# A change to a kernel

A Trainium2 kernel in Tile for eight cores. Each change is traced through the code before it is run; then its result is given, and at the end why.

## The inputs

From the reference program:

~~~python
kernel_name = 'mk_seq_postln_d1_jaxref_r8_44db34'
~~~

The reference program's inputs, by name, type and shape, before any split over the cores:

~~~text
L0_attn_hidden_states: bfloat16 [2, 1024, 512]
L0_attn_up_w: bfloat16 [128, 512]
L0_attn_gate_w: bfloat16 [128, 512]
L0_attn_local_point: bfloat16 [128]
L0_attn_local_approx_output: bfloat16 [512, 128]
L0_attn_fuse_weight: bfloat16 [512, 128, 6]
L0_attn_discount_factor: bfloat16 [6]
L0_attn_ffn_gate_w: bfloat16 [1248, 512]
L0_attn_ffn_up_w: bfloat16 [1248, 512]
L0_attn_ffn_down_w: bfloat16 [512, 1248]
L0_ffn_c1_w: bfloat16 [16, 512]
L0_ffn_c2_w: bfloat16 [1792, 16]
L0_ffn_w1: bfloat16 [1792, 512]
L0_ffn_w2t: bfloat16 [1792, 512]
~~~

## The kernel

This version passes the check below.

~~~python
import concourse.bass as bass
from concourse import mybir
from concourse.masks import make_identity
from concourse.replica_groups import get_dma_mask_from_physical, logical_to_physical_core_id
from concourse.libnrt import PhysicalAddress
BF = mybir.dt.bfloat16
F32 = mybir.dt.float32
ACT = mybir.ActivationFunctionType
OP = mybir.AluOpType
AX = mybir.AxisListType
ENG = mybir.EngineType
def input_shard_spec():
    return {"L0_attn_hidden_states": (None, ("core_a", "core_b", "hbm"), None)}
def kernel(tc, ins, outs):
    nc = tc.nc
    out = outs[0]
    H, S, F, G, I = 512, 128, 1248, 6, 1792
    NB = 14
    CH = NB * 32
    hs = ins["L0_attn_hidden_states"]
    gw, uw, lp = ins["L0_attn_gate_w"], ins["L0_attn_up_w"], ins["L0_attn_local_point"]
    lao, fuse, disc = ins["L0_attn_local_approx_output"], ins["L0_attn_fuse_weight"], ins["L0_attn_discount_factor"]
    fg, fu, fd = ins["L0_attn_ffn_gate_w"], ins["L0_attn_ffn_up_w"], ins["L0_attn_ffn_down_w"]
    c1, c2, w1, w2 = ins["L0_ffn_c1_w"], ins["L0_ffn_c2_w"], ins["L0_ffn_w1"], ins["L0_ffn_w2t"]
    with (
        tc.sbuf_pool(name="const", bufs=1) as cp,
        tc.sbuf_pool(name="work", bufs=3) as wp,
        tc.sbuf_pool(name="small", bufs=4) as sp,
        tc.psum_pool(name="acc", bufs=2) as accp,
        tc.psum_pool(name="mm", bufs=2) as mmp,
        tc.psum_pool(name="pi", bufs=1) as pip,
        tc.psum_pool(name="res", bufs=1) as resp,
        tc.psum_pool(name="tp", bufs=2) as tpp,
        tc.manual_schedule(engines={ENG.PE, ENG.SP, ENG.DVE, ENG.Activation, ENG.Pool}),
    ):
        def ct(shape, name, dt=BF):
            return cp.tile(shape, dt, name=name)
        xT = ct([128, 4, 256], "xT")
        gwn, uwn = ct([128, H], "gwn"), ct([128, H], "uwn")
        gwT, uwT = ct([128, 4, S], "gwT"), ct([128, 4, S], "uwT")
        laoT = ct([128, H], "laoT")
        fgT, fuT = ct([128, 4, F], "fgT"), ct([128, 4, F], "fuT")
        fdT = ct([128, 10, H], "fdT")
        c1T = ct([128, 4, 16], "c1T")
        c2n, c2x, c2T = ct([128, NB * 16], "c2n"), ct([128, NB, 32], "c2x"), ct([128, CH], "c2T")
        w1T, w2n = ct([128, 4, I], "w1T"), ct([128, 14, H], "w2n")
        zrs, zs = [ct([128, 4, 32], f"zr{t}") for t in range(2)], [ct([128, 128], f"z{t}") for t in range(2)]
        fun, fuT6 = ct([128, 4, S, G], "fun"), ct([128, G, H], "fuT6")
        xns = [ct([128, H], f"xn{t}") for t in range(2)]
        lpb, dcb = ct([128, 1], "lpb"), ct([128, G], "dcb")
        ident, wz = ct([128, 128], "ident"), ct([128, 512], "wz")
        T, L = nc.sync.dma_start_transpose, nc.sync.dma_start
        nc.vector.memset(wz[:], 0.0)
        L(out=xns[0][:], in_=hs[0, :, :])
        nc.scalar.dma_start(out=xns[1][:], in_=hs[1, :, :])
        L(out=gwn[:], in_=gw[:, :])
        nc.scalar.dma_start(out=uwn[:], in_=uw[:, :])
        nc.gpsimd.dma_start(out=lpb[:], in_=lp.rearrange("(p o) -> p o", o=1))
        nc.gpsimd.dma_start(out=dcb[:], in_=disc[:].unsqueeze(0).to_broadcast([128, G]))
        make_identity(nc, ident[:])
        base, nd, e6 = ct([128, G], "base", F32), ct([128, G], "nd", F32), ct([128, G], "e6", F32)
        nc.gpsimd.memset(base[:], 2.718281828459045)
        fuv = fuse.rearrange("(j p) s g -> p j s g", p=128)
        def paced(dst, first, src, after):
            nc.gpsimd.tensor_copy(out=first, in_=after)
            nc.gpsimd.dma_start(out=dst, in_=src)
        def paced_fuse(i, after):
            paced(fun[:, i], fun[0:1, i, 0, 0:1], fuv[:, i], after)
        paced_fuse(0, xns[1][0:1, 0:1])
        nc.gpsimd.tensor_scalar(out=nd[:], in0=dcb[:], scalar1=-1.0, scalar2=None, op0=OP.mult)
        nc.gpsimd.tensor_tensor(out=e6[:], in0=base[:], in1=nd[:], op=OP.pow)
        lpf, eps = ct([128, 1], "lpf", F32), ct([128, 1], "eps", F32)
        nc.vector.memset(eps[:], 1e-5)
        warm = [sp.tile([128, 1], F32, name="warm") for _ in range(2)]
        nc.scalar.activation(out=warm[0][:], in_=eps[:], func=ACT.Silu)
        FP = ((0, 256), (256, 512), (512, 768), (768, 1024), (1024, F))
        for i, (f0, f1) in enumerate(FP):
            T(out=fgT[:, :, f0:f1], in_=fg[f0:f1, :])
            T(out=fuT[:, :, f0:f1], in_=fu[f0:f1, :])
        FUSE_AFTER = (fun[0:1, 0, 0, 0:1], fgT[0:1, 0, FP[2][0]:FP[2][0] + 1], fgT[0:1, 0, FP[3][0]:FP[3][0] + 1])
        for i, after in enumerate(FUSE_AFTER):
            paced_fuse(i + 1, after)
        nc.gpsimd.memset(c2x[:], 0.0)
        for t in range(2):
            nc.gpsimd.memset(zrs[t][:], 0.0)
        T(out=fdT[:, 0:6, :], in_=fd[:, 0:768])
        T(out=fdT[:, 6:10, :], in_=fd[:, F - 512:F])
        T(out=laoT[:], in_=lao[:, :])
        w2v = w2.rearrange("(j p) d -> p j d", p=128)
        paced(c2n[:], c2n[0:1, 0:1], c2.rearrange("(p j) r -> p (j r)", p=128), fdT[0:1, 0, 0:1])
        paced(w2n[:, 0:2, :], w2n[0:1, 0, 0:1], w2v[:, 0:2, :], fdT[0:1, 1, 0:1])
        T(out=c1T[:], in_=c1[:, :])
        for a, b in ((0, 2), (2, 3), (3, 4)):
            T(out=w1T[:, :, a * CH:b * CH], in_=w1[a * CH:b * CH, :])
        for j0, j1 in ((2, 3), (3, 4), (4, 6), (6, 7), (7, 8), (8, 9)):
            L(out=w2n[:, j0:j1, :], in_=w2v[:, j0:j1, :])
        def mm(o, l, r, start=True, stop=True):
            nc.tensor.matmul(o, lhsT=l, rhs=r, start=start, stop=stop)
        def ptile():
            return tpp.tile([128, 1024], BF, name="pt", tag="tp")
        def mtile(name, pool=mmp):
            return pool.tile([128, 512], F32, name=name, tag="t")
        def transpose4(dst, src, np_, w, eng):
            pt = ptile()
            for j in range(4):
                nc.tensor.transpose(pt[0:w, j * np_:(j + 1) * np_], src(j), ident[0:np_, 0:np_])
            eng(out=dst, in_=pt[0:w, 0:4 * np_])
        vcopy, acopy = nc.vector.tensor_copy, nc.scalar.copy
        accs = [accp.tile([128, 512], F32, name="acc", tag="acc") for _ in range(2)]
        racc = resp.tile([128, 512], F32, name="racc")
        for i in range(4):
            mm((racc, *accs)[i % 3][:], wz[:, 0:128], wz[:], True, i < 1)
        def first_t(dst, src, pool, tag):
            for j, copy in ((0, vcopy), (2, acopy)):
                pt = pool.tile([128, 1024], BF, name="pt", tag=tag)
                for i in range(2):
                    nc.tensor.transpose(pt[:, i * 128:(i + 1) * 128], src[:, (j + i) * 128:(j + i + 1) * 128], ident[:])
                copy(out=dst[:, j:j + 2, :], in_=pt[:, 0:256].rearrange("p (j s) -> p j s", j=2))
        first_t(xT[:, :, 0:128], xns[0], tpp, "tp")
        first_t(xT[:, :, 128:256], xns[1], mmp, "t")
        first_t(gwT, gwn, tpp, "tp")
        first_t(uwT, uwn, mmp, "t")
        vcopy(out=lpf[:], in_=lpb[:])
        tm = ct([128, 7, 256], "tm")
        ps = tpp.tile([128, 2, 256], F32, name="ps", tag="tp")
        for i, w in enumerate((gwT, uwT)):
            for k in range(4):
                mm(ps[:, i, :], w[:, k, :], xT[:, k, :], k == 0, k == 3)
        d, d2, dk = ct([128, 256], "d", F32), ct([128, 256], "d2", F32), ct([128, 256], "dk", F32)
        nc.vector.tensor_scalar(out=d[:], in0=ps[:, 0, :], scalar1=lpf[:], scalar2=None, op0=OP.subtract)
        prev = ct([128, 256], "q0", F32)
        nc.vector.tensor_tensor(out=prev[:], in0=ps[:, 1, :], in1=d[:], op=OP.mult)
        acopy(out=tm[:, 6, :], in_=ps[:, 1, :])
        qs = [prev]
        def power(m):
            if m == 0:
                nc.vector.tensor_tensor(out=d2[:], in0=d[:], in1=d[:], op=OP.mult)
                nc.vector.scalar_tensor_tensor(out=dk[:], in0=d2[:], scalar=6.25, in1=d[:], op0=OP.is_le, op1=OP.mult)
            else:
                qs.append(ct([128, 256], f"q{m}", F32))
                nc.vector.tensor_tensor(out=qs[m][:], in0=qs[m - 1][:], in1=(dk if m == 4 else d)[:], op=OP.mult)
        def term(m):
            nc.scalar.activation(out=tm[:, m, :], in_=qs[m][:], func=ACT.Copy, scale=e6[:, m:m + 1])
        act = ct([128, 10, 256], "act")
        def ffn_pair(i, mid=None):
            fs = (2 * i, 2 * i + 1)
            pg, pu = mtile("pg"), mtile("pu", pip)
            for p, w in ((pg, fgT), (pu, fuT)):
                if p is pu and mid is not None:
                    fuse_t(mid)
                for j, f in enumerate(fs):
                    f0 = f * 128 if f < 6 else F - (10 - f) * 128
                    for k in range(4):
                        mm(p[:, j * 256:(j + 1) * 256], w[:, k, f0:f0 + 128], xT[:, k, :], k == 0, k == 3)
            sg = wp.tile([128, 512], F32, name="sg")
            nc.scalar.activation(out=sg[:], in_=pg[:], func=ACT.Silu)
            nc.vector.tensor_tensor(out=act[:, 2 * i:2 * i + 2, :].rearrange("p f t -> p (f t)"), in0=sg[:], in1=pu[:], op=OP.mult)
            if i == 3:
                nc.vector.memset(act[0:32, 6, :], 0.0)
            for f in fs:
                if 0 < f <= G:
                    term(f - 1)
                if f < G:
                    power(f)
        def fuse_t(j):
            pt = ptile()
            for g in range(G):
                nc.tensor.transpose(pt[:, g * 128:(g + 1) * 128], fun[:, j, :, g], ident[:])
            (acopy if j % 2 else vcopy)(out=fuT6[:, :, j * 128:(j + 1) * 128], in_=pt[:, 0:768].rearrange("p (g h) -> p g h", g=G))
        for i in range(5):
            ffn_pair(i, i - 1 if i > 1 else None)
            if i == 0:
                fuse_t(0)
            if i == 3:
                acopy(out=accs[0][:], in_=xns[0][:])
        nc.scalar.activation(out=warm[1][:], in_=eps[:], func=ACT.Abs_reciprocal_sqrt)
        acopy(out=accs[1][:], in_=xns[1][:])
        def c2_weights():
            nc.vector.tensor_copy(out=c2x[:, :, 0:16], in_=c2n[:].rearrange("p (j r) -> p j r", r=16))
            nc.vector.transpose(out=c2T[:].rearrange("r (p j) -> r j p", p=32), in_=c2x[:])
        def s_part(t, m0, m1):
            acc, tok = accs[t], slice(t * 128, (t + 1) * 128)
            for m in range(m0, m1):
                mm(acc[:], tm[:, m, tok], laoT[:] if m == 6 else fuT6[:, m, :], False, t == 0 and m == 6)
        def down(t, f0, f1):
            acc, tok = accs[t], slice(t * 128, (t + 1) * 128)
            for f in range(f0, f1):
                mm(acc[:], act[:, f, tok], fdT[:, f, :], False, t == 1 and f == 9)
        def ln_stats(acc):
            st = sp.tile([128, 1, 6], F32, name="st")
            nc.vector.bn_stats(out=st[:, 0, :], in_=acc[:])
            return ln_aggr(st)
        def ln_aggr(st):
            mv, rs = sp.tile([128, 2], F32, name="mv"), sp.tile([128, 1], F32, name="rs")
            nc.vector.bn_aggr(out=mv[:], in_=st[:])
            nc.scalar.activation(out=rs[:], in_=mv[:, 1:2], func=ACT.Abs_reciprocal_sqrt, bias=eps[:])
            return mv, rs
        def negate(mv):
            neg = sp.tile([128, 1], F32, name="neg")
            nc.vector.tensor_scalar(out=neg[:], in0=mv[:, 0:1], scalar1=-1.0, scalar2=None, op0=OP.mult)
            return neg
        def ln_norm(dst, src, rs, neg, pool_nm=False):
            nm = sp.tile([128, 1], F32, name="nm")
            if pool_nm:
                nc.gpsimd.tensor_tensor(out=nm[:], in0=neg[:], in1=rs[:], op=OP.mult)
            else:
                nc.scalar.activation(out=nm[:], in_=neg[:], func=ACT.Copy, scale=rs[:])
            nc.scalar.activation(out=dst, in_=src, func=ACT.Identity, scale=rs[:], bias=nm[:])
        xls = [ct([128, H], f"xl{t}") for t in range(2)]
        xlTs = [ct([128, 4, 128], f"xlT{t}") for t in range(2)]
        def xl_t(t):
            if t == 0:
                for j, copy in ((0, vcopy), (2, acopy)):
                    pt = ptile()
                    for i in range(2):
                        nc.tensor.transpose(pt[:, i * 128:(i + 1) * 128], xls[t][:, (j + i) * 128:(j + i + 1) * 128], ident[:])
                    copy(out=xlTs[t][:, j:j + 2, :].rearrange("p k t -> p (k t)"), in_=pt[:, 0:256])
                return
            transpose4(xlTs[t][:].rearrange("p k t -> p (k t)"), lambda k: xls[t][:, k * 128:(k + 1) * 128], 128, 128, acopy)
        def zmm(t):
            pz = tpp.tile([128, 512], F32, name="pz", tag="tp")
            for k in range(4):
                mm(pz[:, 0:16], xlTs[t][:, k, :], c1T[:, k, :], k == 0, k == 3)
            acopy(out=zrs[t][:, :, 0:16], in_=pz[:, 0:16].unsqueeze(1).to_broadcast([128, 4, 16]))
        def z_t(t):
            pt = ptile()
            nc.tensor.transpose(pt[:, 0:128], zrs[t][:].rearrange("p g r -> p (g r)"), ident[:])
            acopy(out=zs[t][:], in_=pt[:, 0:128])
        SEG = ((0, 3), (3, 7), (7, 10), (10, 14))
        hms = [ct([128, I], f"hm{t}") for t in range(2)]
        hmTs = [ct([128, 14, 128], f"hmT{t}") for t in range(2)]
        hrs = [ct([128, I], f"hr{t}") for t in range(2)]
        def ph(t, c, mids={}):
            cs = slice(c * CH, (c + 1) * CH)
            p = mtile("ph")
            for k in range(4):
                if k in mids:
                    mids[k]()
                mm(p[:, 0:CH], xlTs[t][:, k, :], w1T[:, k, cs], k == 0, k == 3)
            return lambda: nc.scalar.activation(out=hrs[t][:, cs], in_=p[:, 0:CH], func=ACT.Relu)
        def pis(t):
            ps = [p.tile([128, 512], F32, name="pi", tag=tag) for p, tag in
                  ((tpp, "tp"), (tpp, "tp"), (pip, "t"), (accp, "acc"))]
            for g, p in enumerate(ps):
                rows = slice(32 * g, 32 * g + 32)
                nc.tensor.matmul(p[:, 0:CH], lhsT=zs[t][rows, :], rhs=c2T[rows, :], start=True, stop=True,
                                 tile_position=(32 * g, 0))
            return [p[:, 0:CH].rearrange("p (b i) -> p b i", i=32) for p in ps]
        def bmax(pv):
            bm = sp.tile([128, NB], F32, name="bm")
            nc.vector.tensor_reduce(out=bm[:], in_=pv, axis=AX.X, op=OP.max)
            return bm
        def ge(pv, bm=None):
            bm = bm or bmax(pv)
            mk = wp.tile([128, CH], BF, name="mk")
            nc.vector.tensor_tensor(out=mk[:].rearrange("p (b i) -> p b i", i=32), in0=pv,
                                    in1=bm[:].unsqueeze(2).to_broadcast([128, NB, 32]), op=OP.is_ge)
            return mk
        def mask(t, c, mk, eng=nc.gpsimd):
            cs = slice(c * CH, (c + 1) * CH)
            eng.tensor_tensor(out=hms[t][:, cs], in0=hrs[t][:, cs], in1=mk[:], op=OP.mult)
        accs2 = []
        def hm_t(t, j0, j1):
            return T(out=hmTs[t][:, j0:j1, :], in_=hms[t][:, j0 * 128:j1 * 128])
        CUT = (0, 384, 512)
        def acc2(t, pools):
            accs2.append([p.tile([128, CUT[h + 1] - CUT[h]], F32, name="acc2", tag=tag)[:] if p else racc[:, 0:CUT[1]]
                          for h, (p, tag) in enumerate(pools)])
        def down2(t, j0, j1, halves=(0, 1)):
            for h in halves:
                acc, c0, c1 = accs2[t][h], CUT[h], CUT[h + 1]
                for j in range(j0, j1):
                    mm(acc, hmTs[t][:, j, :], w2n[:, j, c0:c1], j == 0 and (t, h) != (1, 0), j == 13)
                    if j == 0 and t and h:
                        mm(acc, xlTs[t][:, 3, :], ident[:], False, False)
        ys = ct([128, 2, H], "ys")
        def ln2(t, st, srcs):
            mv, rs = sp.tile([128, 2], F32, name="mv"), sp.tile([128, 1], F32, name="rs")
            nc.vector.bn_aggr(out=mv[:], in_=st[:])
            nc.scalar.activation(out=rs[:], in_=mv[:, 1:2], func=ACT.Abs_reciprocal_sqrt, bias=eps[:])
            diff = wp.tile([128, 512 - CUT[1]], F32, name="diff")
            nc.vector.tensor_scalar(out=diff[:], in0=srcs[1], scalar1=mv[:, 0:1], scalar2=None, op0=OP.subtract)
            nc.vector.tensor_scalar(out=ys[:, t, 0:CUT[1]], in0=srcs[0], scalar1=mv[:, 0:1], scalar2=rs[:],
                                    op0=OP.subtract, op1=OP.mult)
            nc.scalar.activation(out=ys[:, t, CUT[1]:512], in_=diff[:], func=ACT.Copy, scale=rs[:])
        s_part(0, 0, 6)
        down(0, 0, 6)
        s_part(1, 0, 2)
        down(0, 6, 10)
        s_part(0, 6, 7)
        mv, rs = ln_stats(accs[0])
        ln_norm(xls[0][:], accs[0][:], rs, negate(mv))
        s_part(1, 2, 7)
        down(1, 0, 3)
        down(1, 3, 5)
        xl_t(0)
        c2_weights()
        down(1, 5, 8)
        zmm(0)
        down(1, 8, 10)
        z_t(0)
        st = sp.tile([128, 1, 6], F32, name="st")
        nc.vector.bn_stats(out=st[:, 0, :], in_=accs[1][:])
        pvs = []
        relu = ph(0, 0, {2: lambda: pvs.extend(pis(0))})
        mv, rs = ln_aggr(st)
        bm = bmax(pvs[0])
        neg = negate(mv)
        mk = ge(pvs[0], bm)
        relu()
        ln_norm(xls[1][:], accs[1][:], rs, neg, pool_nm=True)
        mask(0, 0, mk)
        ph(0, 1)()
        PIECES = (((1,), (3, 5), (4, 7), (2,), (6,)), ((1,), (2, 4), (3, 5), (7,), (6,)))
        lands = [[ct([128, len(ranks), H], f"land{t}{ranks[0]}") for ranks in PIECES[t]] for t in range(2)]
        bm1 = bmax(pvs[1])
        mask(0, 1, ge(pvs[1], bm1))
        bm2 = bmax(pvs[2])
        hm_t(0, *SEG[0])
        hm_t(0, *SEG[1])
        bm3 = bmax(pvs[3])
        mk = ge(pvs[2], bm2)
        ph(0, 2, {3: lambda: xl_t(1)})()
        mask(0, 2, mk)
        hm_t(0, *SEG[2])
        mk = ge(pvs[3], bm3)
        relu = ph(0, 3, {3: lambda: zmm(1)})
        pvs = []
        relu1 = ph(1, 0, {1: lambda: z_t(1), 3: lambda: pvs.extend(pis(1))})
        relu()
        nc.scalar.dma_start(out=w2n[:, 9:14, :], in_=w2v[:, 9:14, :])
        mask(0, 3, mk)
        hm_t(0, *SEG[3])
        relu1()
        acc2(0, ((accp, "acc"), (tpp, "tp")))
        bm0, bm1 = bmax(pvs[0]), bmax(pvs[1])
        mask(1, 0, ge(pvs[0], bm0))
        ph(1, 1)()
        mask(1, 1, ge(pvs[1], bm1))
        bm2 = bmax(pvs[2])
        ph(1, 2)()
        bm3 = bmax(pvs[3])
        hm_t(1, *SEG[0])
        hm_t(1, *SEG[1])
        nc.gpsimd.remote_dma_hostgen_rebase()
        ph(1, 3)()
        mk2, mk3 = ge(pvs[2], bm2), ge(pvs[3], bm3)
        acopy(out=racc[:, 0:CUT[1]], in_=xls[1][:, 0:CUT[1]])
        mask(1, 2, mk2, nc.vector)
        mask(1, 3, mk3, nc.vector)
        last = hm_t(1, 7, 14)
        flat = [e for es in lands for e in es]
        for i, e in enumerate(flat[:-1]):
            t, j = (1, 3) if i == len(flat) - 2 else (0, SEG[i % 4][0])
            nc.gpsimd.tensor_copy(out=e[:, 0, 0:1], in_=hmTs[t][:, j, 0:1])
        mark = nc.gpsimd.memset(flat[-1][:, 0, 0:1], 0.0)
        tc.add_manual_dep(mark.ins, last.ins.name, mybir.DependencyInfo(
            mybir.DependencyClass.Sync, mybir.DependencyReason.DATA), reason="no remote write beside a transposing load")
        down2(0, *SEG[0])
        down2(0, *SEG[1])
        for h in range(2):
            down2(0, SEG[2][0], SEG[3][1], halves=[h])
        y0 = [wp.tile([128, CUT[h + 1] - CUT[h]], F32, name=f"y{h}") for h in range(2)]
        for h, y in enumerate(y0):
            nc.vector.tensor_tensor(out=y[:], in0=accs2[0][h], in1=xls[0][:, CUT[h]:CUT[h + 1]], op=OP.add)
        st2 = sp.tile([128, 2, 6], F32, name="st2")
        for h, y in enumerate(y0):
            nc.vector.bn_stats(out=st2[:, h, :], in_=y[:])
        ln2(0, st2, [y[:] for y in y0])
        acc2(1, ((None, None), (pip, "t")))
        down2(1, *SEG[0])
        down2(1, *SEG[1])
        st2 = sp.tile([128, 2, 6], F32, name="st2")
        for h in range(2):
            down2(1, SEG[2][0], SEG[3][1], halves=[h])
            stats = nc.vector.bn_stats(out=st2[:, h, :], in_=accs2[1][h])
            if h == 0:
                y = wp.tile([128, CUT[1]], F32, name="y0")
                copy = acopy(out=y[:], in_=accs2[1][0])
                tc.add_manual_dep(copy.ins, stats.ins.name, mybir.DependencyInfo(
                    mybir.DependencyClass.Sync, mybir.DependencyReason.DATA), reason="one reader of a PSUM bank at a time")
        ln2(1, st2, (y[:], accs2[1][1]))
        flat = [e[:] for e in flat]
        with tc.collective(replica_groups=[list(range(8))], shared_outs=flat, sems=len(flat)) as cc:
            for t in range(2):
                ov = out[t, :, :].rearrange("(r p) d -> p r d", p=128)
                for arm in tc.SwitchCoreId([ENG.Pool, ENG.SP], n=128):
                    rank = arm.logical % 8
                    first = arm.logical - rank
                    dst = logical_to_physical_core_id(first)
                    masks = {r: get_dma_mask_from_physical(logical_to_physical_core_id(first + r), dst) for r in range(1, 8)}
                    pieces = list(zip(lands[t], cc.sems[t * len(PIECES[0]):], PIECES[t]))
                    if rank == 0:
                        nc.gpsimd.dma_start(out=ov[:, 0, :], in_=ys[:, t, :])
                        if t == 0:
                            cc.wait_entry_barrier(synchronizes=flat)
                        for e, sem, ranks in pieces:
                            cc.wait_inc(sem, sum(masks[r].bit_count() for r in ranks), acquire=[e[:]])
                            step = ranks[-1] - ranks[0] or 1
                            nc.sync.dma_start(out=ov[:, ranks[0]:ranks[-1] + 1:step, :], in_=e[:])
                    else:
                        pa = PhysicalAddress.from_phys(dst, node_id=arm.node_id_4)
                        assert pa.rid == arm.pa.rid
                        (e, sem, ranks), = [piece for piece in pieces if rank in piece[2]]
                        cc.remote_dma(e[:, ranks.index(rank), :], ys[:, t, :], remote_sem=sem, pid=pa.pnc,
                                      routing_id=pa.rid, dma_engine_mask=masks[rank])
~~~

## The check

Each version is built for the chip and then run in the instruction-level simulator with its race detector on. The run must end, and the outputs must be finite and agree with the reference within bounds. A version can fail by a data race, a semaphore race, a deadlock, NaN or inf, wrong values, a read of memory that it has not written, or a refusal by the build. The simulator fills memory that was never written with NaN and refuses most reads of bytes that still belong to an earlier tile. Tile gives a tile its slot at its first write; tiles of one tag take their slots in the order in which the code first writes them, while other ready work may be reordered; a deadlock over slots is found when the kernel is built. The race detector takes semaphore waits and drains, with what follows from them, as order. Queue order serves between TensorE's matmuls and transposes, except in the row-tile case below; on another engine it does not order a compute instruction's write after an earlier compute instruction's read, whatever the distance. It also counts as data races, when nothing orders them, two engines on one PSUM bank and 32-partition quadrant, reads included; two matmuls from different row tiles of one tiling mode into one bank and quadrant; and two Pool instructions in which different Q7 cores both read or both write the same 16 partitions, the cores being counted from each operand's start partition. A wait on an engine's compute instruction covers its earlier compute instructions. Most reads of SBUF or PSUM bytes last written under another tensor's name are refused, padding included.

## Change 1, to the kernel above

~~~diff
--- before.py
+++ after.py
@@ -381,7 +381,8 @@
                     mybir.DependencyClass.Sync, mybir.DependencyReason.DATA), reason="one reader of a PSUM bank at a time")
         ln2(1, st2, (y[:], accs2[1][1]))
         flat = [e[:] for e in flat]
-        with tc.collective(replica_groups=[list(range(8))], shared_outs=flat, sems=len(flat)) as cc:
+        with tc.collective(replica_groups=[list(range(8))], shared_outs=flat, sems=len(flat) - 2) as cc:
+            sems = [cc.sems[:5], [cc.sems[0], *cc.sems[5:], cc.sems[4]]]
             for t in range(2):
                 ov = out[t, :, :].rearrange("(r p) d -> p r d", p=128)
                 for arm in tc.SwitchCoreId([ENG.Pool, ENG.SP], n=128):
@@ -389,7 +390,7 @@
                     first = arm.logical - rank
                     dst = logical_to_physical_core_id(first)
                     masks = {r: get_dma_mask_from_physical(logical_to_physical_core_id(first + r), dst) for r in range(1, 8)}
-                    pieces = list(zip(lands[t], cc.sems[t * len(PIECES[0]):], PIECES[t]))
+                    pieces = list(zip(lands[t], sems[t], PIECES[t]))
                     if rank == 0:
                         nc.gpsimd.dma_start(out=ov[:, 0, :], in_=ys[:, t, :])
                         if t == 0:
~~~

### Trace

1. The hunks in order.
 - Hunk 1, first line: `sems=len(flat)` becomes `sems=len(flat) - 2`. `PIECES` has five entries per `t`, so `flat` has 10 and the collective now holds 8 semaphores.
 - Hunk 1, second line: `sems = [cc.sems[:5], [cc.sems[0], *cc.sems[5:], cc.sems[4]]]`, a new Python list of handles.
 - Hunk 2: `zip(lands[t], cc.sems[t * len(PIECES[0]):], PIECES[t])` becomes `zip(lands[t], sems[t], PIECES[t])`.
 - No tile, pool tag, PSUM bank, shape or landing buffer changes.

2. Do the counts still fit? With s0..s7, `sems[0]` is s0,s1,s2,s3,s4. `sems[1]` is s0, then s5,s6,s7, then s4. Both have length 5, so `zip` drops no piece, and no index exceeds 7. This closes.

3. Mapping by hand.
 - t=0: (1,)→s0, (3,5)→s1, (4,7)→s2, (2,)→s3, (6,)→s4.
 - t=1: (1,)→s0, (2,4)→s5, (3,5)→s6, (7,)→s7, (6,)→s4.
 Two semaphores now serve two messages each: s0 for both sends of rank 1, s4 for both sends of rank 6. Before the change, t=1 began at index 5 and every piece had its own. Landing tiles stay distinct: `land01` and `land11` for rank 1, `land06` and `land16` for rank 6.

4. Does sender and receiver agreement survive? Both sides take their semaphore from the same `pieces` list; a sender picks `rank in piece[2]`. Rank 1 therefore sends `ys[:, 0, :]` with `remote_sem` s0 and later `ys[:, 1, :]` with s0. Rank 0 waits on s0 in both trips. Total increments on s0 are 2·b1, where b1 is `masks[1].bit_count()`, and the two waits ask for b1 each. If `wait_inc` asks for a further b1 each time, as its name suggests, the totals balance and no hang follows. The body of `wait_inc` is not printed; an absolute threshold would be worse, since the second wait would already be met by the first message.

5. Which increments can meet the first wait on s0? Rank 0's SP runs `cc.wait_inc(sem, ..., acquire=[e[:]])` with e = `land01`, threshold b1. Is the t=1 send held until that wait has passed?
 On rank 1 the instructions are `cc.remote_dma(e[:, ...], ys[:, t, :], remote_sem=sem, ...)` for t=0 and then t=1. The second needs `ys[:, 1, :]`, written by `ln2(1, ...)`. That is local work on rank 1, and the collective stands after it in the code. No line returns an acknowledgement from rank 0 to rank 1 between the two sends. The call `cc.wait_entry_barrier` stands only at `if t == 0`, ahead of rank 0's first waits. The sender has no wait for the landing of its first message in the printed lines.

6. Could order among the DMA engines rescue this? Both sends use `dma_engine_mask=masks[rank]`, the same engines. The Trainium skill's DMA page says each engine's semaphore write lands after that engine's own earlier writes, but nothing orders DMAs across engines. With b1 above 1, one engine can post its t=0 and t=1 increments while another has not finished its t=0 part; s0 then reaches b1 with part of `land01` still missing. That page names exactly this hazard: two DMAs in flight on one semaphore can satisfy the first count by increments of the second, and it asks for one semaphore per in-flight slot. The value of `masks[1]` is not printed; if it had one bit, the increments would arrive in that engine's order, but the printed code sums bit counts, so several engines are provided for.

7. The same trace for s4: the threshold is b6, the two messages come from rank 6, and again no return path separates them. The rank 0 wait for `land06` is last in t=0, so SP may reach it after the t=1 message of rank 6 has begun arriving, which makes the mixture easy to reach.

8. Are the two-rank pieces a similar fault? s1 counts ranks 3 and 5 and waits for the sum of both masks, so every contribution is needed before the wait passes. s2, s5 and s6 work the same way, while s3 and s7 have one sender and one message. These close.

9. Landing-tile hazards: each message has its own tile, and SP reads it after its wait, so no overwrite is introduced. The consequence of steps 5 to 7 is an early read of `land01` or `land06`, downstream of the ambiguous wait.

10. Weighing: sizes, totals and indices hold, so a build refusal or hang is unlikely. The fault is that the t=0 waits on s0 and s4 can be met by t=1 increments that nothing orders after those waits. A data race on the landing tile is the consequence, and wrong values would need unlucky timing. The forecast is a semaphore race; the remaining doubt is an unseen order inside the collective's helpers.

Verdict before the run: it fails with a semaphore race (chance of passing: 14 in 100).

### Result

The version failed with a semaphore race.

~~~text
concourse.bass_interp.WorkerRaceCondition: Worker process crashed during simulation: 1 (exit code 1)
Worker 1 raised bass_rust.SemaphoreRace: SP (I-5134) waits for semaphore $101 collective_0_88 >= 16, which can be met by core 1 (I-768) (incremented it to 16) and also by core 1 (I-1072) (incremented it to 32): on hardware the wait may pass after either.
~~~

## Trying a fix

Steps 5 and 6 found it: the message's wait for 16 on $101 is the `land01` wait on s0; core 1's I-768 and I-1072 are rank 1's unordered `t=0` and `t=1` sends. s4 repeats it. Each shared slot needs one wait counting both messages.

~~~diff
--- before.py
+++ after.py
@@ -383,5 +383,5 @@
         flat = [e[:] for e in flat]
         with tc.collective(replica_groups=[list(range(8))], shared_outs=flat, sems=len(flat) - 2) as cc:
-            sems = [cc.sems[:5], [cc.sems[0], *cc.sems[5:], cc.sems[4]]]
+            sems = [[*cc.sems[i:i + 4], cc.sems[i]] for i in (0, 4)]
             for t in range(2):
                 ov = out[t, :, :].rearrange("(r p) d -> p r d", p=128)
@@ -396,6 +396,8 @@
                         if t == 0:
                             cc.wait_entry_barrier(synchronizes=flat)
-                        for e, sem, ranks in pieces:
-                            cc.wait_inc(sem, sum(masks[r].bit_count() for r in ranks), acquire=[e[:]])
+                        for i, (e, sem, ranks) in enumerate(pieces):
+                            if i < 4:
+                                group = pieces[::4] if i == 0 else [pieces[i]]
+                                cc.wait_inc(sem, sum(masks[r].bit_count() for p in group for r in p[2]), acquire=[p[0][:] for p in group])
                             step = ranks[-1] - ranks[0] or 1
                             nc.sync.dma_start(out=ov[:, ranks[0]:ranks[-1] + 1:step, :], in_=e[:])
~~~

Eight semaphores remain. Within each `t`, ranks 1 and 6 share one, and a single count covers both before `land01` or `land06` (then `land11` or `land16`) is read, as already happens for ranks 3 and 5. No slot is used in both trips, so no uncounted increment is left. The new risk is one announcement acquiring two buffers; `acquire` takes a list, so it weighs little. Chance of passing: 91 in 100.

The patched version passed the check.

The pass confirms that one total over both messages, acquiring both tiles, satisfies the detector with eight semaphores; the patched version was not run on a chip. It cures the fault. It gives up the change's sharing across `t`, and the read of `land01` now also waits for rank 6. One wait that counts both messages is a cure but not the only one, as the sentence "Each shared slot needs one wait counting both messages" has it: an order of the second message's increments after the first wait, or after the first message's increments, would also do. The change's mapping could stay if one wait at `t=1` counted both trips before either tile is read; that was not run.

## Why change 1 failed

A wait for at least a count is safe from another core's increment that it did not count only where that increment is ordered after the wait, or after the increments that it counted. The message reports a case with neither order. Before the change, `cc.sems[t * len(PIECES[0]):]` protected these lines: ten semaphores, one per landing tile, left no further increment to meet a wait.

On a chip the wait may pass after either, as the message says, and by step 6 part of `land01` may then still be missing.

The trace in hindsight. Step 5 decided it, with its missing return path. Its words "Rank 0's SP runs `cc.wait_inc(...)`" are false: that call only declares a count, and the later `dma_start` that reads `e` waits. The mapping in step 3 recounts correctly, but its "Two semaphores now serve two messages each" is false as a count: s1, s2, s5 and s6 serve two messages each as well, under one total. Only s0 and s4 newly carry two messages under separate totals.

Step 9's "each message has its own tile" is false for the two-rank pieces: ranks 3 and 5 at `t=0` land in separate slots of one tile, `land03`. The messages of ranks 1 and 6 do have their own. The early read of step 9 and the data race of step 10 were not reported by the run.

The wait for 16 settles step 6's doubt about one mask bit in part: `masks[1].bit_count()` is likely 16. Step 4's total of 2·b1 fits the final 32; the threshold of the second wait is not shown, and the absolute-threshold aside was a guess about an unprinted body. The pair on s4 in step 7 was not run to a report; in the patched version ranks 1 and 6 share a semaphore within one trip, under one total.

To carry over. When a change lets two remote sends share a semaphore, look for an order that puts the second send's increments after the receiver's first wait or after the increments which that wait counts, or for one wait that counts both sends. Program order on the sender alone gives none of these when the sends are spread over several DMA engines.
